# A change to a kernel

A Trainium2 kernel in raw Bass. Each change is traced through the code before it is run; then its result is given, and at the end why.

## The inputs

From the reference program:

~~~python
kernel_name = 'mk_macaron_d1_jaxref_r8_54efab'
_drawn_inputs = setup_inputs
def setup_inputs(seed: int=0):
    np.random.seed(seed)
    _w = jnp.asarray
    def _L0_attn_setup():
        import jax, jax.numpy as jnp
        import numpy as np
        B, S, D, H = (2, 256, 128, 16)
        HD = D // H
        def _rope_cos_sin(seq_len, head_dim, base=10000.0):
            i = jnp.arange(head_dim // 2, dtype=jnp.float32)
            theta = base ** (-2.0 * i / head_dim)
            m = jnp.arange(seq_len, dtype=jnp.float32)
            ang = jnp.outer(m, theta)
            return (jnp.cos(ang), jnp.sin(ang))
        def _apply_rope(x, cos, sin):
            xr = x[..., 0::2]
            xi = x[..., 1::2]
            c = cos[None, :, None, :]
            s = sin[None, :, None, :]
            out_r = xr * c - xi * s
            out_i = xr * s + xi * c
            return jnp.stack([out_r, out_i], axis=-1).reshape(x.shape)
        key = jax.random.key(seed)
        ks = jax.random.split(key, 7)
        sc = 1.0 / np.sqrt(D)
        return {'x': jax.random.normal(ks[0], (B, S, D), dtype=jnp.float32), 'wq_w': jax.random.normal(ks[1], (D, D), dtype=jnp.float32) * sc, 'wq_b': jax.random.normal(ks[2], (D,), dtype=jnp.float32) * 0.01, 'wk_w': jax.random.normal(ks[3], (D, D), dtype=jnp.float32) * sc, 'wk_b': jax.random.normal(ks[4], (D,), dtype=jnp.float32) * 0.01, 'wv_w': jax.random.normal(ks[5], (D, D), dtype=jnp.float32) * sc, 'wv_b': jax.random.normal(ks[6], (D,), dtype=jnp.float32) * 0.01}
    _L0_attn_in = _L0_attn_setup()
    def _L0_ffn_setup():
        import jax, jax.numpy as jnp
        import numpy as np
        key = jax.random.key(seed)
        k1, k2, k3, k4 = jax.random.split(key, 4)
        B, T, M = (4, 256, 128)
        E, F = (16, 512)
        x = jax.random.normal(k1, (B, T, M), dtype=jnp.float32) * 0.02
        Wg = jax.random.normal(k2, (M, E), dtype=jnp.float32) * 0.02
        w1 = jax.random.normal(k3, (E, M, F), dtype=jnp.float32) * 0.02
        w2 = jax.random.normal(k4, (E, F, M), dtype=jnp.float32) * 0.02
        return {'x': x, 'Wg': Wg, 'w1': w1, 'w2': w2}
    _L0_ffn_in = _L0_ffn_setup()
    _d = {'L0_attn_x': _L0_attn_in['x'], 'L0_attn_wq_w': _L0_attn_in['wq_w'], 'L0_attn_wq_b': _L0_attn_in['wq_b'], 'L0_attn_wk_w': _L0_attn_in['wk_w'], 'L0_attn_wk_b': _L0_attn_in['wk_b'], 'L0_attn_wv_w': _L0_attn_in['wv_w'], 'L0_attn_wv_b': _L0_attn_in['wv_b'], 'L0_ffn_Wg': _L0_ffn_in['Wg'], 'L0_ffn_w1': _L0_ffn_in['w1'], 'L0_ffn_w2': _L0_ffn_in['w2']}
    _x0 = _d['L0_attn_x']
    _d['L0_attn_x'] = jax.random.normal(jax.random.fold_in(jax.random.key(seed), 1), (8, 512, 128), dtype=_x0.dtype)
    del _x0
    return _d
def setup_inputs(seed=0):
    import zlib
    import numpy as np
    out = dict(_drawn_inputs(seed))
    spreads = {}
    factors = {'L0_attn_wq_b': 8.0,
     'L0_attn_wk_b': 8.0,
     'L0_attn_wv_b': 5.327,
     'L0_ffn_Wg': 8.0,
     'L0_ffn_w1': 8.0,
     'L0_ffn_w2': 8.0}
    for name, (base, spread) in spreads.items():
        noise = np.random.default_rng([zlib.crc32(name.encode()), seed]).standard_normal(out[name].shape)
        drawn = base * np.exp(spread * noise) if base else spread * noise
        out[name] = jnp.asarray(drawn.astype(out[name].dtype))
    for name, factor in factors.items():
        out[name] = (out[name] * factor).astype(out[name].dtype)
    return out
~~~

## The kernel

This version passes the check below. Parts that the changes do not touch are left out, as marked.

~~~python
from contextlib import ExitStack
import concourse.bass as bass
from concourse import mybir
ALU = mybir.AluOpType
ACT = mybir.ActivationFunctionType
AX = mybir.AxisListType
F32 = mybir.dt.float32
BF16 = mybir.dt.bfloat16
I32 = mybir.dt.int32
U32 = mybir.dt.uint32
P = 128
BATCH, SEQ, D = 8, 512, 128
TOKENS = BATCH * SEQ
TT = SEQ // P
EXPERTS, HID = 16, 512
CAP = TOKENS // EXPERTS
ST = CAP // P
FC = HID // P
ROW = D + 2 + EXPERTS
LOGITS = D + 2
EPS = 1e-5
NOWHERE = 1 << 20
UNROLL = 4
class Steps:
    def __init__(self, eng, sem, start=0):
        self.eng, self.sem, self.start, self.n = eng, sem, start, 0
    def did(self, instruction):
        instruction.then_inc(self.sem, 1)
        self.n += 1
    def settle(self):
        self.eng.wait_ge(self.sem, self.start + self.n)
STAGES = 2
TILES = TOKENS // P
GROUP = 8
GROUPS = TILES // GROUP
TABLE = 2
NO_ROW = TOKENS
HEADS, HEAD_DIM = 16, 8
QUADS = HEADS // 4
Q_PARTS = (0, 0, 0, 1, 2, 1)
K_PARTS = (1, 2, 0, 0, 0, 1)
SLOTS = len(Q_PARTS)
PARTS = 3
HALF_BANKS = (0, 2)
PART_SLOTS = (((0, 2, 1), (3, 5, 2), (4, 4, 1)),
              ((2, 4, 1), (0, 5, 5), (1, 1, 1)))
ROWS = SLOTS * HEAD_DIM
SHIFTS = 3
UNITS = 8
ALL_QUADS = BATCH * QUADS
# ... lines 51 to 59 stand in the diff
                         expert_iota, token_number, out):
    SCALE = 1.0 / float(HEAD_DIM) ** 0.5
    with ExitStack() as ctx:
        def sb(name, shape, dt):
            return ctx.enter_context(nc.sbuf_tensor(name, shape, dt))
        def sem(name):
            return ctx.enter_context(nc.semaphore(name))
        y_rows = nc.dram_tensor("y_rows", (TOKENS + 1, D), F32).ap()
        slots = nc.dram_tensor("slots", (TOKENS, ROW), F32).ap()
        ident = sb("ident", [P, P], F32)
        counters = sb("counters", [P, 2, P], BF16)
        iota_e = sb("iota_e", [P, EXPERTS], F32)
        iota_low = sb("iota_low", [P, EXPERTS], F32)
        numbers = sb("numbers", [P, TOKENS // P], I32)
        wg_sb = sb("wg_sb", [P, EXPERTS], F32)
        wg_centred = sb("wg_centred", [P, EXPERTS], F32)
        averaging = sb("averaging", [P, P], F32)
        w2_sb = sb("w2_sb", [P, EXPERTS, FC, D], F32)
        w1_ring = sb("w1_ring", [P, UNROLL, HID], F32)
        stage = sb("stage", [P, STAGES, TT, ROW], F32)
        xn_t = sb("xn_t", [P, 2, SEQ], F32)
        minus_half = sb("minus_half", [P, TT], F32)
        top = sb("top", [P, TT], F32)
        tied = sb("tied", [P, TT, EXPERTS], F32)
        first = sb("first", [P, TT], F32)
        apart = sb("apart", [P, TT, EXPERTS], F32)
        onehot = sb("onehot", [P, TT, EXPERTS], BF16)
        place = sb("place", [P, TT, EXPERTS], F32)
        carry = sb("carry", [P, EXPERTS], F32)
        loc = sb("loc", [P, TT], F32)
        base = sb("base", [P, TT], F32)
        over = sb("over", [P, TT], F32)
        dest = sb("dest", [P, STAGES, TT], I32)
        all_stats = sb("all_stats", [P, GROUP, 6], F32)
        all_moments = sb("all_moments", [P, GROUP, 2], F32)
        all_spread = sb("all_spread", [P, TILES], F32)
        all_rstd = sb("all_rstd", [P, TILES], F32)
        all_minus_half = sb("all_minus_half", [P, GROUP], F32)
        group_top = sb("group_top", [P, GROUP], F32)
        all_below = sb("all_below", [P, TILES, EXPERTS], F32)
        group_tied = sb("group_tied", [P, GROUP, EXPERTS], F32)
        group_onehot = sb("group_onehot", [P, 2, GROUP, EXPERTS], BF16)
        group_scaled = sb("group_scaled", [P, GROUP, EXPERTS], F32)
        group_exp = sb("group_exp", [P, GROUP, EXPERTS], F32)
        group_place = sb("group_place", [P, GROUP, EXPERTS], F32)
        group_sum = sb("group_sum", [P, GROUP], F32)
        weight_of = sb("weight_of", [P, TILES], F32)
        all_first = sb("all_first", [P, TILES], F32)
        all_loc = sb("all_loc", [P, TILES], F32)
        group_base = sb("group_base", [P, GROUP], F32)
        group_over = sb("group_over", [P, GROUP], F32)
        y_row_of = sb("y_row_of", [P, TILES], I32)
        token_parts = sb("token_parts", [P, TILES, TABLE], BF16)
        int_iota = sb("int_iota", [P, CAP], I32)
        place_iota = sb("place_iota", [P, CAP], BF16)
# ... lines 115 to 130 left out
        psum = ctx.enter_context(nc.psum_tensor("psum", [P, 8, 512], F32))
# ... lines 132 to 228 left out
        neg_max = sb("neg_max", [P, 2, 2, UNITS], F32)
        shift_rest = sb("shift_rest", [P, 2, UNITS], F32)
        shift_parts = sb("shift_parts", [P, 2, 2, SHIFTS, UNITS], BF16)
        shift_t = sb("shift_t", [2 * SHIFTS * UNITS, P], BF16)
# ... lines 233 to 278 left out
        prep_kept = sem("prep_kept")
# ... lines 280 to 289 left out
        def keep_array_busy(pe, count, bank):
            for _ in range(count):
                nc.tensor.matmul(psum[:, bank, 0:2 * P], counters[:, 0, :], counters[:, :, :].rearrange("p a b -> p (a b)"),
                                 start=True, stop=True)
# ... lines 294 to 348 left out
        def choose_group(dve, steps, g):
            logits = psum[:, 4 + g % 2, 0:GROUP * EXPERTS].rearrange("p (t e) -> p t e", e=EXPERTS)
# ... lines 351 to 353 left out
            steps.did(nc.vector.tensor_reduce(group_top[:, :], logits, AX.X, ALU.max))
            steps.settle()
            nc.vector.tensor_tensor(below_of, logits, group_top[:, :].unsqueeze(2).broadcast_to([P, GROUP, EXPERTS]),
# ... lines 357 to 585 left out
        def wait_slots(dve, n):
            k, turn = n % UNROLL, n % EXPERTS // UNROLL
            if n < EXPERTS:
                dve.wait_ge(slots_gathered[k], 16 * ST * (turn + 1))
            else:
                dve.wait_ge(slots_loaded[k], 16 * (turn + 1))
        def wait_rows(dve, n):
            k, turn = n % UNROLL, n % EXPERTS // UNROLL
            if n >= EXPERTS and turn > 0:
                dve.wait_ge(rows_written[k], 16 * ST * turn)
            elif n >= UNROLL:
                dve.wait_ge(y_written[k], 16 * (turn if n < EXPERTS else EXPERTS // UNROLL))
# ... lines 598 to 733 left out
                if n in (1, 3, 5, 7):
                    find_y_rows(pool, n // 2)
                if n in (4, 6, 8, 10):
                    invert_group(pool, n // 2 - 2)
                    scale_group(pool, n // 2 - 2)
        def pool_experts(pool):
            first, last = EXPERTS, 2 * EXPERTS
            for n in range(first, first + 3):
                invert_slot_deviation(pool, n, n % UNROLL)
            for n in range(first, last):
                if n + 3 < last:
                    invert_slot_deviation(pool, n + 3, (n + 3) % UNROLL)
                scatter_rows(pool, n)
        def pe_experts(pe, layer):
            first, last = layer * EXPERTS, (layer + 1) * EXPERTS
            turn_slots(pe, first, 0)
            expert_in(pe, first, first + 1)
            for n in range(first, last):
                if n + 1 < last:
                    expert_in(pe, n + 1)
                expert_out(pe, n, n + 2 < last)
        def act_experts(act, layer):
            first, last = layer * EXPERTS, (layer + 1) * EXPERTS
            keep_slots_turned(act, first, 0)
            rectify_part(act, first, 0, 0)
            keep_slots_turned(act, first + 1, 1)
            rectify_part(act, first, 0, 2)
            if layer == 1:
                slot_exponentials(act, first)
                slot_exponentials(act, first + 1)
            for n in range(first, last):
                if n + 1 < last:
                    rectify(act, n + 1, (n + 1) % UNROLL)
                if n + 2 < last:
                    keep_slots_turned(act, n + 2, (n + 2) % UNROLL)
                if layer == 1 and n + 2 < last:
                    slot_exponentials(act, n + 2)
                if n in (5, 7, 9, 11):
                    group_exponentials(act, (n - 5) // 2)
        def dve_experts(dve, layer):
            first, last = layer * EXPERTS, (layer + 1) * EXPERTS
            for n in range(first, first + 2):
                measure_slots(dve, n)
                centre_slots(dve, n, n % UNROLL)
            for n in range(first, last):
                if n + 2 < last:
                    measure_slots(dve, n + 2)
                    dve.wait_ge(slot_xn_t_placed, n + 1)
                    centre_slots(dve, n + 2, (n + 2) % UNROLL)
                if layer == 0:
                    if n < 3 * (GROUPS - 1):
                        measure_piece(dve, n // 3 + 1, n % 3)
                    keep_expert(dve, n)
                    if n in (6, 8, 10, 12):
                        weigh_group(dve, n // 2 - 3)
# ... lines 789 to 801 stand in the diff
        def ring_bank(item):
            return 2 + 2 * (RING_AT[item] % 3)
        def wait_ring(pe, item):
            if RING_AT[item] >= 3:
                kind, q, j = RING_ORDER[RING_AT[item] - 3]
                pe.wait_ge(scores_used if kind == "scores" else max_used, q * UNITS + j + 1)
        def batch_bench(b):
            uses = {}
            for g in range(QUADS):
                if b * QUADS + g + 1 < ALL_QUADS:
                    uses[g * UNITS + SHIFT_AT] = ("shift", b * QUADS + g + 1)
            if b > 0:
                uses[USES_AT["sums of before"]] = ("sums", 2 * b - 1)
            uses[USES_AT["sums"]] = ("sums", 2 * b)
            if b + 2 < BATCH:
                for c in (0, 2):
                    uses[USES_AT["project%d" % c]] = ("project", b + 2, c)
                uses |= {USES_AT["turn"]: ("turn", b + 2), USES_AT["v"]: ("v", b + 2)}
            if b > 0:
                for kind in ("tokens", "logits", "counts"):
                    uses[USES_AT[kind]] = (kind, b - 1)
            return {divmod(at, UNITS): use for at, use in uses.items()}
        def bench_order():
            order = [(("turn", 1), 0)] + [(("project", 1, c), (c + 1) % 2) for c in range(4)] + [(("v", 1), 1)]
            order.append((("shift", 0), 0))
            for b in range(BATCH):
                uses = batch_bench(b)
                for g in range(QUADS):
                    q = b * QUADS + g
                    for j in range(UNITS):
                        pair = q // 2
                        if (g, j) in uses:
                            order.append((uses[g, j], pair % 2 if g % 2 == 0 and j < 2 else (pair + 1) % 2))
                        if g % 2 == 0 and j == 2:
                            order.append((("weighed", pair), pair % 2))
            order += [((kind, n), 0) for kind, n in (("sums", ALL_PAIRS - 1), ("tokens", BATCH - 1),
                                                     ("logits", BATCH - 1), ("counts", BATCH - 1))]
            return order
        def bench_done(what):
            kind, n = what[:2]
            if kind == "weighed":
                return o_kept, n + 1
            if kind == "shift":
                return shift_kept, n + 1
            if kind == "sums":
                return (sums_ready, n + 1) if n < ALL_PAIRS - 1 else (attended_ready, ALL_QUADS)
            if kind == "tokens":
                return xn_t_ready, n + 1
            if kind == "logits":
                return below_ready, n + 1
            if kind == "counts":
                return carry_ready, n + 2
            return prep_kept, kept_before(n) + (1 if kind == "turn" else prepared_of(n) if kind == "v"
                                                else projection_at(n, what[-1]))
        BENCH_ORDER = bench_order()
        BENCH = dict(BENCH_ORDER)
        BENCH |= {("turn", 0): 2, ("v", 0): 7} | {("project", 0, c): 3 + c for c in range(4)}
# ... lines 859 to 944 left out
        def rotate_placed(dve, c, side):
            at = 2 * c + side
            dve.wait_ge(prep_placed, 2 + at)
            nc.vector.scalar_tensor_tensor(proj[:, at, :], psum[:, BENCH["project", 0, at], :], bias_sb[:, at:at + 1],
# ... lines 949 to 999 left out
        def kept_before(n):
            return 0 if n == 0 else 2 + sum(prepared_of(m) for m in range(1, n))
        def projection_at(n, c):
            return 2 + (c if n < 2 else c // 2)
        def prep_turn(pe, n):
            pe.wait_ge(prep_xn_ready, n)
            wait_bench(pe, ("turn", n))
            for t in range(TT):
                i = nc.tensor.transpose(psum[:, BENCH["turn", n], t * P:(t + 1) * P], prep_xn[:, t, :], ident[:, :])
            i.then_inc(prep_placed, 1)
        def prep_keep_turned(act, n):
            act.wait_ge(prep_placed, placed_before(n) + 1)
            nc.scalar.copy(prep_xn_t[:, :], psum[:, BENCH["turn", n], :]).then_inc(prep_kept, 1)
        def project(pe, n, c):
            pe.wait_ge(prep_kept, kept_before(n) + 1)
            wait_bench(pe, ("project", n, c))
            w = (wq_sb, wk_sb)[c // 2][:, c % 2, :]
            nc.tensor.matmul(psum[:, BENCH["project", n, c], :], w, prep_xn_t[:, :], start=True, stop=True
                             ).then_inc(prep_placed, 1)
        def keep_projection(act, n, c):
# ... lines 1020 to 1022 left out
            nc.scalar.activation(proj[:, c, :], psum[:, BENCH["project", n, c], :], ACT.Identity,
                                 bias=bias_sb[:, c:c + 1]).then_inc(prep_kept, 1)
        def project_v(pe, n):
            pe.wait_ge(prep_kept, kept_before(n) + 1)
            wait_bench(pe, ("v", n))
            for t in range(TT):
                i = nc.tensor.matmul(psum[:, BENCH["v", n], t * D:(t + 1) * D], prep_xn_t[:, t * P:(t + 1) * P],
                                     wv_sb[:, :], start=True, stop=True)
            i.then_inc(prep_placed, 1)
        def keep_v(act, n):
# ... lines 1033 to 1035 left out
            nc.scalar.copy(v_flat[:, n % 3, :, :], psum[:, BENCH["v", n], :].rearrange("p (t d) -> p t d", t=TT)
                           ).then_inc(prep_kept, 1)
        def rotate_by(eng, unit, n, c, side):
            if n >= 2:
                eng.wait_ge(swapped[c], (n - 1) * 4 * 16)
            else:
                eng.wait_ge(prep_kept, kept_before(n) + projection_at(n, 2 * c + side))
# ... lines 1043 to 1083 left out
        def swap_partners(eng, n, c):
            eng.wait_ge(prep_kept, kept_before(n) + projection_at(n, 2 * c))
            for at in range(4):
                eng.dma_start(proj[at::4, 2 * c + 1, :], proj[at ^ 2::4, 2 * c, :]).then_inc(swapped[c], 16)
        def load_side(eng, q, c):
            n, g = divmod(q, QUADS)
            eng.wait_ge(parts_written[c], (n + 1) * 16 * PARTS)
            if q >= QUADS:
                eng.wait_ge(scores_placed, (q - QUADS + 1) * UNITS)
# ... lines 1093 to 1101 left out
        def fill_v(pool, q):
            n, g = divmod(q, QUADS)
            pool.wait_ge(prep_kept, kept_before(n + 1))
# ... lines 1105 to 1111 left out
        def max_pair(pe, q, j):
            n, g = divmod(q, QUADS)
            pair, tile = divmod(j, TT)
            if j == 0:
                pe.wait_ge(quad_loaded[g], (n + 1) * 64)
            wait_ring(pe, ("max", q, j))
            for par in range(2):
                rows = slice(64 * par, 64 * par + ROWS)
                i = nc.tensor.matmul(psum[:, ring_bank(("max", q, j)) + par, :],
                                     q_ring[rows, g, pair, tile * P:(tile + 1) * P], k_ring[rows, g, pair, :],
                                     start=True, stop=True)
            i.then_inc(max_placed, 1)
        def take_max(dve, q, j):
            bank = ring_bank(("max", q, j))
            if j == 0 and q >= 2:
                dve.wait_ge(shift_ready, q - 1)
            dve.wait_ge(max_placed, q * UNITS + j + 1)
            nc.vector.tensor_reduce(neg_max[:, q % 2, :, j], psum[:, bank:bank + 2, :], AX.X, ALU.max,
                                    negate=True).then_inc(max_used, 1)
        def split_shift(pool, q):
            largest, parts_of = neg_max[:, q % 2, :, :], shift_parts[:, q % 2, :, :, :]
            pool.wait_ge(max_used, (q + 1) * UNITS)
# ... lines 1134 to 1144 left out
        def turn_shift(pe, q):
            pe.wait_ge(shift_ready, q + 1)
            wait_bench(pe, ("shift", q))
            nc.tensor.matmul(psum[0:2 * SHIFTS * UNITS, BENCH["shift", q], 0:P],
                             shift_parts[:, q % 2, :, :, :].rearrange("p a i j -> p (a i j)"), ident_bf[:, :],
                             start=True, stop=True).then_inc(shift_placed, 1)
        def keep_shift(act, q):
# ... lines 1152 to 1154 left out
            nc.scalar.copy(shift_t[:, :], psum[0:2 * SHIFTS * UNITS, BENCH["shift", q], 0:P]).then_inc(shift_kept, 1)
        def load_shift_side(eng, q, par):
            eng.wait_ge(shift_kept, q + 1)
            first = 64 * par + ROWS
            eng.dma_start(q_ring[first:first + SHIFTS, q % QUADS, :, :],
                          shift_t[par * SHIFTS * UNITS:(par + 1) * SHIFTS * UNITS, :]).then_inc(shift_loaded, 16)
# ... lines 1161 to 1163 left out
        def score_pair(pe, q, j):
            g = q % QUADS
            tile, pair = divmod(j, 2)
# ... lines 1167 to 1175 left out
        def exponential(act, q, j):
            tile, pair = divmod(j, 2)
            bank = ring_bank(("scores", q, j))
            act.wait_ge(scores_placed, q * UNITS + j + 1)
            nc.scalar.activation(probs[:, tile, 2 * pair:2 * pair + 2, :], psum[:, bank:bank + 2, :], ACT.Exp, scale=SCALE
                                 ).then_inc(scores_used, 1)
        def weigh(pe, q, tile, half):
            pair, odd = divmod(q, 2)
# ... lines 1184 to 1187 left out
            if half == 0:
                pe.wait_ge(scores_used, q * UNITS + 2 * tile + 2)
# ... lines 1190 to 1200 left out
        def turn_sums(pe, pair):
            pe.wait_ge(o_kept, pair + 1)
            wait_bench(pe, ("sums", pair))
            for t in range(TT):
                i = nc.tensor.transpose(psum[:, BENCH["sums", pair], t * P:(t + 1) * P], out_t[:, t * P:(t + 1) * P],
                                        ident[:, :])
            i.then_inc(o_turned, 1)
        def turned_sums(pair):
            return psum[:, BENCH["sums", pair], :].rearrange("p (n c) -> p n c", c=32)
# ... lines 1210 to 1216 left out
            nc.scalar.copy(sums_kept[:, pair % 2, :, :], turned_sums(pair)[:, :, 0:PAIR_COLS]).then_inc(sums_ready, 1)
        def invert_sums(dve, pair):
            dve.wait_ge(sums_ready, pair + 1)
            nc.vector.reciprocal(weight[:, pair % 2, :, :], sums_kept[:, pair % 2, :, HEAD_DIM::HEAD_DIM + 1]
                                 ).then_inc(weight_ready, 1)
        def divide(pool, pair):
            pool.wait_ge(weight_ready, pair + 1)
            if pair % 2 == 0 and pair > 0:
                pool.wait_ge(x2_ready, pair // 2)
            for odd in range(2):
                first = odd * (HEAD_DIM + 1)
                nc.gpsimd.tensor_tensor(
                    attended_of(2 * pair + odd),
                    sums_kept[:, pair % 2, :, first:first + HEAD_DIM].rearrange("p (t h) d -> p t h d", t=TT),
                    weight[:, pair % 2, :, odd].rearrange("p (t h) -> p t h", t=TT).unsqueeze(3)
                    .broadcast_to([P, TT, 4, HEAD_DIM]), ALU.mult).then_inc(attended_ready, 1)
        def divide_last(dve, pair):
            dve.wait_ge(o_turned, pair + 1)
            nc.vector.reciprocal(weight[:, pair % 2, :, :], turned_sums(pair)[:, :, HEAD_DIM:PAIR_COLS:HEAD_DIM + 1]
                                 ).then_inc(weight_ready, 1)
            dve.wait_ge(weight_ready, pair + 1)
            dve.wait_ge(attended_ready, 2 * pair)
            for odd in range(2):
                first = odd * (HEAD_DIM + 1)
                nc.vector.tensor_tensor(
                    attended_of(2 * pair + odd),
                    turned_sums(pair)[:, :, first:first + HEAD_DIM].rearrange("p (t h) d -> p t h d", t=TT),
                    weight[:, pair % 2, :, odd].rearrange("p (t h) -> p t h", t=TT).unsqueeze(3)
                    .broadcast_to([P, TT, 4, HEAD_DIM]), ALU.mult).then_inc(attended_ready, 1)
        def wait_residual(eng, b, quads):
            eng.wait_ge(attended_ready, b * QUADS + quads)
            if b >= 2:
                eng.wait_ge(dispatched[b % 2], 16 * TT * (b // 2))
            if b > 0:
                eng.wait_ge(x2_passed, b * 16)
        def add_residual(eng, unit, b):
            wait_residual(eng, b, QUADS)
            unit.tensor_tensor(stage[:, b % 2, :, 0:D], x1_rows[:, b % 4, :, :], attended[:, :, :], ALU.add
                               ).then_inc(x2_ready, 1)
        def add_early_residual(pool, b):
            wait_residual(pool, b, 2)
            nc.gpsimd.tensor_tensor(stage[:, b % 2, :, 0:D // 2], x1_rows[:, b % 4, :, 0:D // 2],
                                    attended[:, :, 0:D // 2], ALU.add).then_inc(early_residual, 1)
        def add_late_residual(dve, b):
            wait_residual(dve, b, QUADS)
            dve.wait_ge(early_residual, 1)
            nc.vector.tensor_tensor(stage[:, b % 2, :, D // 2:D], x1_rows[:, b % 4, :, D // 2:],
                                    attended[:, :, D // 2:], ALU.add).then_inc(x2_ready, 1)
        def pass_x2(sp, b):
            sp.wait_ge(x2_ready, b + 1)
            sp.dma_start(out[b * SEQ:(b + 1) * SEQ, :].rearrange("(t p) d -> p t d", p=P), stage[:, b % 2, :, 0:D]
                         ).then_inc(x2_passed, 16)
        def pe_batch(pe, b):
            uses = batch_bench(b)
            for g in range(QUADS):
# ... lines 1272 to 1279 stand in the diff
                            turn_shift(pe, n)
                        elif kind == "sums":
                            turn_sums(pe, n)
                        elif kind == "turn":
                            prep_turn(pe, n)
                        elif kind == "project":
                            project(pe, n, uses[g, j][2])
                        elif kind == "v":
                            project_v(pe, n)
                        else:
                            wait_bench(pe, uses[g, j])
                            bank = BENCH[uses[g, j]]
                            if kind == "tokens":
                                turn_tokens(pe, n, n % 2, bank)
                            elif kind == "logits":
                                gate_logits(pe, n, n % 2, bank)
                            else:
                                count_places(pe, n, bank)
                    if j >= 2:
                        weigh(pe, q, (j - 2) // 2, j % 2)
                    elif q > 0:
                        weigh(pe, q - 1, TT - 1, j)
        def act_batch(act, b):
            uses = batch_bench(b)
            for g in range(QUADS):
                q = b * QUADS + g
                for j in range(UNITS):
                    exponential(act, q, j)
                    if g % 2 == 0 and j == 1 and q > 0:
                        keep_sums(act, q // 2 - 1)
                    if (g, j) in uses:
                        kind, n = uses[g, j][:2]
                        if kind == "shift":
                            keep_shift(act, n)
                        elif kind == "sums":
                            keep_turned_sums(act, n)
                        elif kind == "turn":
                            prep_keep_turned(act, n)
                        elif kind == "project":
                            keep_projection(act, n, uses[g, j][2])
                        elif kind == "v":
                            keep_v(act, n)
                        elif kind == "tokens":
                            keep_turned(act, n, n % 2, BENCH[uses[g, j]])
        def dve_batch(dve, b):
            r = b - 1
            for g in range(QUADS):
# ... lines 1327 to 1334 stand in the diff
                        invert_sums(dve, 2 * b)
                    if b + 2 < BATCH:
                        if at == STEPS_AT["measure first"]:
                            prep_measure_half(dve, b + 2, 0)
                        if at == STEPS_AT["measure second"]:
                            prep_measure_half(dve, b + 2, 1)
                        if at == STEPS_AT["aggregate"]:
                            prep_aggregate(dve, b + 2)
                    if b > 0:
                        if at == STEPS_AT["top"]:
                            take_top(dve, r, BENCH["logits", r])
                        if at == STEPS_AT["below"]:
                            keep_below(dve, r, r % 2, BENCH["logits", r])
                        if at == STEPS_AT["first"]:
                            take_first(dve, r)
                        if at == STEPS_AT["place"]:
                            take_places(dve, r, BENCH["counts", r])
                        if at == STEPS_AT["loc"]:
                            take_loc(dve, r)
        def pool_batch(pool, b):
            q, r = b * QUADS, b - 1
            split_shift(pool, q + 1)
            if b > 0:
                fill_v(pool, q + 3)
            if b + 2 < BATCH:
                prep_invert(pool, b + 2)
                prep_normalize_tile(pool, nc.gpsimd, b + 2, 0)
                prep_normalize_tile(pool, nc.gpsimd, b + 2, 1)
                prep_normalize_tile(pool, nc.gpsimd, b + 2, 2)
                prep_normalize_tile(pool, nc.gpsimd, b + 2, 3)
            if b + 3 < BATCH:
                gather_y_next(pool, b + 3, 0)
                gather_y_next(pool, b + 3, 1)
            if b > 0:
                divide(pool, 2 * b - 1)
            if b + 3 < BATCH:
                gather_y_next(pool, b + 3, 2)
            if b > 0:
                add_residual(pool, nc.gpsimd, r)
            if b + 3 < BATCH:
                gather_y_next(pool, b + 3, 3)
            split_shift(pool, q + 2)
            if b + 1 < BATCH:
                fill_v(pool, q + 4)
            if 2 <= b < BATCH - 1:
                scatter_token_tile(pool, r - 1, (r - 1) % 2, 0)
            if b + 3 < BATCH:
                weigh_y(pool, b + 3)
            if 2 <= b < BATCH - 1:
                scatter_token_tile(pool, r - 1, (r - 1) % 2, 1)
            if b + 3 < BATCH:
                add_y(pool, b + 3)
            if 2 <= b < BATCH - 1:
                scatter_token_tile(pool, r - 1, (r - 1) % 2, 2)
                scatter_token_tile(pool, r - 1, (r - 1) % 2, 3)
# ... lines 1390 to 1432 left out
        def sp_batch(sp, b):
            for g in range(QUADS):
# ... lines 1435 to 1437 left out
                if QUADS <= q + 3 < ALL_QUADS:
                    load_quad(sp, q + 3)
                if q + 1 < ALL_QUADS:
# ... lines 1441 to 1444 left out
                if b + 2 < BATCH and g * UNITS <= USES_AT["project0"] < (g + 1) * UNITS:
                    swap_partners(sp, b + 2, 0)
                if b + 2 < BATCH and g * UNITS <= USES_AT["project2"] < (g + 1) * UNITS:
# ... lines 1448 to 1454 left out
        LAST_QUAD = ALL_QUADS - 1
# ... lines 1456 to 1549 left out
            rotate(pool, nc.gpsimd, 1, 1)
            split(pool, nc.gpsimd, 1, 1)
            attend_all(pool, pool_batch)
            scatter_tokens(pool, LAST_ROUTED, LAST_ROUTED % 2)
            pool.wait_ge(x2_passed, 16 * BATCH)
            pool_experts(pool)
        @block.vector
        def _(dve):
            nc.vector.memset(averaging[:, :], 1.0 / P).then_inc(averaging_ready, 1)
            nc.vector.memset(carry[:, :], 0.0).then_inc(carried_clear, 1)
            nc.vector.memset(k_ring[:, :, :, :], 1.0).then_inc(ring_cleared, 1)
            for odd in range(2):
                ones = odd * (HEAD_DIM + 1) + HEAD_DIM
                nc.vector.memset(v_ring[:, odd::2, :, :, ones:ones + 1], 1.0)
                if odd:
                    nc.vector.memset(v_ring[:, odd::2, :, :, 0:HEAD_DIM + 1], 0.0)
                i = nc.vector.memset(v_ring[:, odd::2, :, :, ones + 1:], 0.0)
            i.then_inc(ring_cleared, 1)
            dve.wait_ge(consts_loaded, 16 * len(routing_constants))
            dve.wait_ge(carried_clear, 1)
            dve.wait_ge(iotas_ready, 2)
            steps = Steps(dve, group_step)
            for piece in range(3):
                measure_piece(dve, 0, piece)
            centre_gate(dve)
            for g in range(0, GROUPS, 2):
                choose_group(dve, steps, g)
                choose_group(dve, steps, g + 1)
                place_group(dve, steps, g)
                place_group(dve, steps, g + 1)
            read_table(dve)
            nc.vector.memset(carry[:, :], 0.0).then_inc(carry_ready, 1)
            nc.vector.tensor_copy(ident_bf[:, :], ident[:, :])
            dve_experts(dve, 0)
            steps = Steps(dve, half_step)
            steps.did(add_half(dve, 0))
            steps.settle()
            measure_half(dve, steps, 0)
            add_half(dve, 1).then_inc(x1_ready, 1)
            dve.wait_ge(x1_ready, 1)
            measure_half(dve, steps, 1)
            normalize_half(dve, 0).then_inc(half_xn_ready, 1)
            normalize_half(dve, 1).then_inc(half_xn_ready, 1)
            dve.wait_ge(weights_loaded, 16 * len(attention_constants))
            rotate_placed(dve, 0, 0)
            rotate_placed(dve, 0, 1)
            add_rotated(dve, 0)
            rotate_placed(dve, 1, 0)
            take_rest(dve, nc.vector, 0, 0)
            rotate_placed(dve, 1, 1)
            keep_third_part(dve, nc.vector, 0, 0)
            add_rotated(dve, 1)
            split(dve, nc.vector, 0, 1)
            add_first_y(dve, 1)
            prep_measure_half(dve, 1, 0)
# ... lines 1605 to 1613 stand in the diff
            s = (BATCH - 1) % 2
            take_top(dve, LAST_ROUTED, BENCH["logits", BATCH - 1])
            keep_below(dve, LAST_ROUTED, s, BENCH["logits", BATCH - 1])
            mark_tied(dve, nc.vector, LAST_ROUTED, s)
            take_first(dve, LAST_ROUTED)
            mark_expert(dve, nc.vector, LAST_ROUTED)
            take_places(dve, LAST_ROUTED, BENCH["counts", BATCH - 1])
            mask_places(dve, nc.vector, LAST_ROUTED)
            take_loc(dve, LAST_ROUTED)
            aim(dve, nc.vector, LAST_ROUTED, s, BATCH - 1)
            dve_experts(dve, 1)
        @block.scalar
        def _(act):
            for dst, src in routing_constants:
                act.dma_start(dst, src).then_inc(consts_loaded, 16)
            for g in range(GROUPS):
                keep_group(act, g)
                load_w2(act, g)
            clear_slots(act)
            act_experts(act, 0)
            act.wait_ge(weights_loaded, 16 * len(attention_constants))
            keep_half_turned(act, 0)
            keep_half_turned(act, 1).then_inc(prep_kept, 1)
            keep_first_part(act, nc.scalar.copy, 0, 0)
            keep_second_part(act, nc.scalar.copy, 0, 0)
            keep_v(act, 0)
            act.wait_ge(ring_cleared, 2)
            write_parts(act, 0, 1)
            load_side(act, 0, 1)
            prep_keep_turned(act, 1)
            for c in range(4):
                keep_projection(act, 1, c)
            keep_v(act, 1)
            keep_shift(act, 0)
            load_shift_side(act, 0, 1)
            attend_all(act, act_batch)
            keep_sums(act, ALL_PAIRS - 1)
            keep_turned(act, LAST_ROUTED, (BATCH - 1) % 2, BENCH["tokens", BATCH - 1])
            act_experts(act, 1)
        @block.tensor
        def _(pe):
            pe.wait_ge(consts_loaded, 16 * len(routing_constants))
            average_gate(pe)
            turn_group(pe, 0)
            turn_group(pe, 1)
            pe.wait_ge(wg_ready, 1)
            group_logits(pe, 0)
            group_logits(pe, 1)
            count_group(pe, 0)
            turn_group(pe, 2)
            count_group(pe, 1)
            group_logits(pe, 2)
            turn_group(pe, 3)
            add_to_table(pe, 0)
            group_logits(pe, 3)
            count_group(pe, 2)
            add_to_table(pe, 1)
            count_group(pe, 3)
            add_to_table(pe, 2)
            add_to_table(pe, 3)
            keep_array_busy(pe, 48, 0)
            pe_experts(pe, 0)
            keep_array_busy(pe, 112, 0)
            pe.wait_ge(weights_loaded, 16 * len(attention_constants))
            turn_half(pe, 0).then_inc(half_placed, 1)
            turn_half(pe, 1).then_inc(prep_placed, 1)
            for c in range(4):
                project(pe, 0, c)
            project_v(pe, 0)
            keep_array_busy(pe, 115, 0)
            pe.wait_ge(ring_cleared, 2)
# ... lines 1685 to 1702 stand in the diff
            keep_array_busy(pe, 4, 2)
            turn_sums(pe, ALL_PAIRS - 1)
            s = (BATCH - 1) % 2
            keep_array_busy(pe, 14, 2)
            wait_bench(pe, ("tokens", BATCH - 1))
            turn_tokens(pe, LAST_ROUTED, s, BENCH["tokens", BATCH - 1])
            keep_array_busy(pe, 4, 2)
            gate_logits(pe, LAST_ROUTED, s, BENCH["logits", BATCH - 1])
            keep_array_busy(pe, 16, 2)
            wait_bench(pe, ("counts", BATCH - 1))
            count_places(pe, LAST_ROUTED, BENCH["counts", BATCH - 1])
            keep_array_busy(pe, 110, 2)
            pe_experts(pe, 1)
def kernel(L0_attn_x, L0_attn_wq_w, L0_attn_wq_b, L0_attn_wk_w, L0_attn_wk_b, L0_attn_wv_w, L0_attn_wv_b,
           L0_ffn_Wg, L0_ffn_w1, L0_ffn_w2):
    import ml_dtypes
    import numpy as np
    import concourse.bacc as bacc
    from concourse.bass_utils import run_bass_kernel_spmd
    quad, par, feat, pair = np.meshgrid(np.arange(QUADS), np.arange(2), np.arange(HEAD_DIM), np.arange(2),
                                        indexing="ij")
    order = ((4 * quad + 2 * pair + par) * HEAD_DIM + feat).reshape(-1)
    partner = order ^ 1
    feature = feat.reshape(-1)
    theta = np.float32(10000.0) ** (np.float32(-2.0) * np.arange(HEAD_DIM // 2, dtype=np.float32)
                                    / np.float32(HEAD_DIM))
    angle = np.outer(np.arange(SEQ, dtype=np.float32), theta.astype(np.float32)).astype(np.float32)
    cosine = np.cos(angle).T[feature // 2]
    sine = np.sin(angle).T[feature // 2] * np.where(feature % 2 == 0, -1.0, 1.0)[:, None]
    a = np.asarray
    arrays = {
        "x": a(L0_attn_x).reshape(TOKENS, D),
        "wq_t": np.stack([a(L0_attn_wq_w)[order].T, a(L0_attn_wq_w)[partner].T], axis=1),
        "wk_t": np.stack([a(L0_attn_wk_w)[order].T, a(L0_attn_wk_w)[partner].T], axis=1),
        "wv_t": a(L0_attn_wv_w).T,
        "qk_bias": np.stack([a(L0_attn_wq_b)[order], a(L0_attn_wq_b)[partner],
                             a(L0_attn_wk_b)[order], a(L0_attn_wk_b)[partner]], axis=1),
        "v_bias": a(L0_attn_wv_b).reshape(1, D),
        "wg": a(L0_ffn_Wg),
        "w1": a(L0_ffn_w1),
        "w2": a(L0_ffn_w2),
        "rope": np.stack([cosine, sine], axis=1).astype(np.float32),
        "identity": np.eye(P, dtype=np.float32),
        "count_mats": np.stack([np.triu(np.ones((P, P)), 1), np.ones((P, P))], axis=1).astype(ml_dtypes.bfloat16),
        "expert_iota": np.stack([np.tile(np.arange(EXPERTS), (P, 1)), np.tile(np.arange(EXPERTS) - EXPERTS, (P, 1))]
                                ).astype(np.float32),
        "token_number": np.arange(TOKENS, dtype=np.int32).reshape(-1, P).T,
    }
    arrays = {name: np.ascontiguousarray(v) for name, v in arrays.items()}
    nc = bacc.Bacc("TRN2", target_bir_lowering=False, num_devices=1)
    args = [nc.dram_tensor(name, v.shape, mybir.dt.from_np(v.dtype), kind="ExternalInput").ap()
            for name, v in arrays.items()]
    out = nc.dram_tensor("out", (TOKENS, D), F32, kind="ExternalOutput").ap()
    macaron_block_kernel(nc, *args, out)
    r = run_bass_kernel_spmd(nc, [arrays], core_ids=[0])
    return r.results[0]["out"].reshape(BATCH, SEQ, D)
~~~

## The check

Each version is built for the chip and then run in the instruction-level simulator with its race detector on. The run must end, and the outputs must be finite and agree with the reference within bounds. A version can fail by a data race, a semaphore race, a deadlock, NaN or inf, wrong values, a read of memory that it has not written, or a refusal by the build. The simulator fills memory that was never written with NaN and refuses most reads of bytes that still belong to an earlier tile.

## Change 1, to the kernel above

~~~diff
--- before.py
+++ after.py
@@ -51,9 +51,10 @@
 ALL_PAIRS = ALL_QUADS // 2
 PAIR_COLS = 2 * (HEAD_DIM + 1)
 PREPARED, PREPARED_LATER = 6, 4
-SHIFT_AT = 3
-USES_AT = {"turn": 5, "project0": 6, "project2": 20, "v": 31,
-           "sums of before": 2, "sums": 24, "tokens": 12, "logits": 17, "counts": 23}
+LEAD = 15
+SHIFT_AT = 4
+USES_AT = {"turn": 5, "project0": 6, "project2": 21, "v": 31,
+           "sums of before": 2, "sums": 24, "tokens": 13, "logits": 17, "counts": 23}
 STEPS_AT = {"measure first": 0, "measure second": 0, "aggregate": 0, "invert before": 2, "invert": 25,
             "top": 17, "below": 17, "first": 20, "place": 22, "loc": 25}
 def macaron_block_kernel(nc, x, wq_t, wk_t, wv_t, qk_bias, v_bias, wg, w1, w2, rope, identity, count_mats,
@@ -789,13 +790,15 @@
                 else:
                     weigh_slots(dve, n)
                     add_expert(dve, n)
+        def ahead(q, j):
+            return divmod(q * UNITS + j + LEAD, UNITS)
         def ring_order():
-            order = [("max", q, j) for q in range(2) for j in range(UNITS)]
+            order = [("max", *divmod(u, UNITS)) for u in range(LEAD)]
             for q in range(ALL_QUADS):
                 for j in range(UNITS):
                     order.append(("scores", q, j))
-                    if q + 2 < ALL_QUADS:
-                        order.append(("max", q + 2, j))
+                    if ahead(q, j)[0] < ALL_QUADS:
+                        order.append(("max", *ahead(q, j)))
             return order
         RING_ORDER = ring_order()
         RING_AT = {item: at for at, item in enumerate(RING_ORDER)}
@@ -1272,8 +1275,8 @@
                 q = b * QUADS + g
                 for j in range(UNITS):
                     score_pair(pe, q, j)
-                    if q + 2 < ALL_QUADS:
-                        max_pair(pe, q + 2, j)
+                    if ahead(q, j)[0] < ALL_QUADS:
+                        max_pair(pe, *ahead(q, j))
                     if (g, j) in uses:
                         kind, n = uses[g, j][:2]
                         if kind == "shift":
@@ -1327,8 +1330,8 @@
                 q = b * QUADS + g
                 for j in range(UNITS):
                     at = g * UNITS + j
-                    if q + 2 < ALL_QUADS:
-                        take_max(dve, q + 2, j)
+                    if ahead(q, j)[0] < ALL_QUADS:
+                        take_max(dve, *ahead(q, j))
                     if b > 0 and at == STEPS_AT["invert before"]:
                         invert_sums(dve, 2 * b - 1)
                     if at == STEPS_AT["invert"]:
@@ -1605,9 +1608,8 @@
             prep_measure_half(dve, 1, 1)
             prep_aggregate(dve, 1)
             prep_normalize(dve, nc.vector, 1)
-            for q in range(2):
-                for j in range(UNITS):
-                    take_max(dve, q, j)
+            for u in range(LEAD):
+                take_max(dve, *divmod(u, UNITS))
             attend_all(dve, dve_batch)
             divide_last(dve, ALL_PAIRS - 1)
             add_late_residual(dve, BATCH - 1)
@@ -1685,18 +1687,18 @@
             pe.wait_ge(prep_kept, kept_before(1))
             pe.wait_ge(sides_rotated, 4)
             prep_turn(pe, 1)
-            for q in range(2):
-                for j in range(UNITS):
-                    max_pair(pe, q, j)
-                    if (q, j) in ((0, 2), (0, 3), (0, 4), (0, 5)):
-                        project(pe, 1, j - 2)
-                    if (q, j) == (0, 6):
-                        project_v(pe, 1)
-                    if (q, j) == (1, 1):
-                        turn_shift(pe, 0)
-                        pe.wait_ge(prep_kept, kept_before(2))
-                    if q == 1 and j > 0:
-                        keep_array_busy(pe, 4, 1)
+            for u in range(LEAD):
+                q, j = divmod(u, UNITS)
+                max_pair(pe, q, j)
+                if (q, j) in ((0, 2), (0, 3), (0, 4), (0, 5)):
+                    project(pe, 1, j - 2)
+                if (q, j) == (0, 6):
+                    project_v(pe, 1)
+                if (q, j) == (1, 1):
+                    turn_shift(pe, 0)
+                    pe.wait_ge(prep_kept, kept_before(2))
+                if q == 1 and j > 0:
+                    keep_array_busy(pe, 4, 1)
             attend_all(pe, pe_batch)
             for half in range(2):
                 weigh(pe, LAST_QUAD, TT - 1, half)
~~~

### Trace

1. The diff, hunk by hunk.
   - Constants: adds `LEAD = 15`. `SHIFT_AT` goes from 3 to 4, `project2` from 20 to 21, `tokens` from 12 to 13.
   - `ahead` and `ring_order`: the maxima run 15 units before the scores instead of 16. This touches PSUM banks 2 to 7 through `RING_AT`.
   - `pe_batch`: `max_pair(pe, *ahead(q, j))`; semaphores `max_placed`, `quad_loaded`.
   - `dve_batch`: `take_max` likewise; `neg_max`, `max_used`.
   - Vector prelude: 15 `take_max` instead of 16.
   - Tensor prelude: 15 `max_pair` with the same side work; bank 1 for `keep_array_busy`.

2. Do the new slots collide in `batch_bench`, whose dictionary would silently drop one? Shifts now sit at 4, 12, 20, 28. The others are 2, 5, 6, 13, 17, 21, 23, 24, 31. All are distinct. The old shift slots 3, 11, 19, 27 with tokens 12 and project2 20 gave the same relative order. The moves stay within their quad and on the same side of `j < 2` (4 to 7, 12, 13, 20, 21 have j at least 4), so the bank picks and `BENCH_ORDER` come out the same as before. `wait_bench` therefore names the same predecessors. `sp_batch` tests `project2` against 16..23, and 21 is still in g = 2.

3. Does the order of instructions on PE match `RING_ORDER`? The list is max units 0..14 at positions 0..14, then for step s (s = 8q + j) scores at 15+2s and max unit 15+s at 16+2s. PE issues the prelude's 15, then `score_pair` and `max_pair(*ahead)`, in that order. Step 0 gives max (1,7), step 1 gives (2,0), step 240 gives unit 255 = (31,7), and step 241 gives q = 32 and is skipped. There are 15+256+241 = 512 items. Each of the 256 max units is issued exactly once; DVE uses the same formula and guard.

4. Are the ring waits right at the seam? A bank pair is `2 + 2 * (at % 3)`, so its earlier user is position at−3.
   - scores 0 at 15 waits for 12 = max unit 12; max unit 15 at 16 waits for 13 = unit 13.
   - scores 1 at 17 waits for unit 14; max unit 16 at 18 waits for scores 0.
   - In the middle, scores s waits for max of step s−2 and max of step s waits for scores s−1, as in the old layout.
   - At the end, position 511 is scores 255 and waits for 508, also scores.

   `max_used` and `scores_used` get one increment per unit, by DVE and ACT in unit order, so `q * UNITS + j + 1` identifies the wanted item. The banks are ordered.

5. Is bank 2 safe for the `keep_array_busy(pe, 4, 2)` after the attention? Position 510 has remainder 0, so bank 2 holds scores 254. `weigh(pe, LAST_QUAD, TT - 1, 0)` waits for `scores_used` at 31·8+8 = 256 before that. This closes it.

6. `neg_max[:, q % 2]` has two copies. `take_max(2,0)` now comes at step 1 and waits `shift_ready` ≥ 1, which is `split_shift(0)`. Generally (q,0) waits for split q−2. `split_shift(q)` waits for `max_used` (q+1)·8, all eight units. Both directions hold.

7. `shift_parts[q % 2]`: `split_shift(q)` writes what `turn_shift(q-2)` read. Its own waits are left out in part, but `max_used` of (q,7) already proves PE reached step 8(q−1), while `turn_shift(q-2)` is at 8(q−3)+4. Matmuls complete in program order on PE, as the Trainium skill says in its TensorE page, so the read is finished. For q = 2, the turn of shift 0 is in the prelude.

8. Does `turn_shift(q+1)` at (q,4) get its input? Max (q+1,7) is unit 8q+15, issued at step 8q = (q,0), four steps before. Then DVE, `split_shift(q+1)`, `turn_shift`. PE waits `shift_ready` ≥ q+2. The chain goes forward. Had `SHIFT_AT` been below 0 of the quad it would have locked, but it is not. In the prelude, `turn_shift(pe, 0)` at (1,1) needs units 0..7 only, all issued.

9. The q_ring shift rows 48..50 (+64) are written by `load_shift_side(q)` after `shift_kept` q+1, which follows `turn_shift(q)` at 8(q−1)+4, past the scores of q−4. `max_pair` reads only `64 * par` to `+ ROWS`, so its new place does not touch those rows. The body rows are rewritten by `load_side` after `scores_placed` of q−4, and the maxima of q−4 precede its scores on PE.

10. Is there a deadlock because Pool's splits become ready one step later? `split_shift(q+1..q+4)` of a batch needed steps −1, 7, 15, 23; now 0, 8, 16, 24. The question is what PE, DVE or ACT does between the old max and the new one that needs Pool work queued behind the split.
    - DVE: `STEPS_AT` has 0, 2, 17, 20, 22, 25. `take_max` comes first in step 0; nothing lies at 31, 7, 15 or 23.
    - PE at 7 and 15: no bench use, only `weigh` of an already started quad. At 31: `v`, which needs `prep_kept` and the bank of an earlier shift, both from ACT. At 23: `counts`, which may need Pool's `mark_expert`, in the lines left out.

11. The `counts` case is the sharp one: if Pool put `mark_expert` after `split_shift(q+4)`, PE would stop at 23 before the max of 24. The printed order on DVE decides it. `take_places` is at step 22, before `take_max` of step 23, and consumes the counts. So even in the old kernel the split that needed step 23's max could not run until the counts were done. Whatever the counts need from Pool must therefore already precede that split, or the passing version would have hung. The order carries over, so no cycle arises.

12. PE also meets `score_pair` of (q+1,0) before the max of step 8(q+1). That score needs shift q+1, whose split needed only step 8q and stands before `split_shift(q+2)` on Pool. Likewise its `weigh` begins two units later. The scores cannot wait for a split that waits for them.

13. DVE `take_places` at 22 waits for PE's `counts` at 23. PE needs for that max of step 21 (scores 23) and scores 22 (max 23); DVE has done step 22's `take_max` already. It moves. `take_top` at 17 waits for logits at 17, with tokens at 13 in front.

14. Prelude side work: `keep_array_busy` in bank 1 still runs only after `kept_before(2)`, and the ACT copy of shift 0 is in bank 0. `max_pair(1,7)` had no attached action but one warm-up call, so dropping it loses no signal. DVE takes (1,7) as its first act of batch 0; Pool's `split_shift(1)` waits for `max_used` 16, reached there. `quad_loaded` is awaited at every j = 0, still met by u = 0 and 8 and later by `ahead`.

15. `project2` at 21: `prep_kept` counts depend on ACT's order turn, project0, project2, v, which is unchanged because `act_batch` reads the same `uses`. The SP swap then waits for it; max (4(b+2),0) comes only at step 32b+49, so its loading has room.

16. Weighing: no fault found. The riskiest new piece is Pool's split waiting for a later max, across `counts` at 23; `take_places` at 22 in front of DVE's next `take_max` closes it. The remaining doubt is Pool, SP and `attend_all` lines that are left out. The forecast is that the version passes.

Verdict before the run: it passes the check (chance of passing: 90 in 100).

### Result

The version passed the check. It also gave the right result on a Trainium2 chip.

## Why change 1 passed

A near version deadlocked:

~~~text
DeadlockException: Deadlock detected!
simulate(): machine quiescent with 12 timeline(s) still parked — deadlock:
  Core 0: ACT waits for PE, PE waits for SP, SP waits for ACT.
  Core 0: ACT is stuck at I-4274 (Activation, kernel.py:1183): scores_placed (Sem240) is 24 and must be >= 25. PE I-6284 (Matmult, kernel.py:1175) would add 1, but comes 2 instructions after I-6282, where PE is stuck; 231 more instructions would add to it.
  Core 0: PE is stuck at I-6282 (EventSemaphore, just before kernel.py:1175): shift_loaded (Sem233) is 96 and must be >= 128. SP I-211 (DMACopy, kernel.py:1162) would add 16, but SP is stuck at it; 57 more instructions would add to it.
[cut]
~~~

From that version to this one:

~~~diff
--- before.py
+++ after.py
@@ -54,6 +54,6 @@
 LEAD = 15
 SHIFT_AT = 4
-USES_AT = {"turn": 5, "project0": 6, "project2": 20, "v": 31,
-           "sums of before": 2, "sums": 24, "tokens": 12, "logits": 17, "counts": 23}
+USES_AT = {"turn": 5, "project0": 6, "project2": 21, "v": 31,
+           "sums of before": 2, "sums": 24, "tokens": 13, "logits": 17, "counts": 23}
 STEPS_AT = {"measure first": 0, "measure second": 0, "aggregate": 0, "invert before": 2, "invert": 25,
             "top": 17, "below": 17, "first": 20, "place": 22, "loc": 25}
~~~

The place where this could most easily have broken is `batch_bench`. Its `uses` is a dictionary keyed by step, and a later assignment silently replaces an earlier one. With `SHIFT_AT = 4` the four shifts of a batch take keys 4, 12, 20 and 28. The change moves `"project2": 21` and `"tokens": 13`, so the nine other keys (2, 5, 6, 13, 17, 21, 23, 24, 31) miss all four.

The near version kept `"project2": 20` and `"tokens": 12`. In batch 0, g = 2 first sets `uses[20] = ("shift", 3)`, then the project loop overwrites it. PE and ACT both read `uses`, so neither `turn_shift(pe, 3)` nor `keep_shift(act, 3)` is ever issued.

The message fits: `scores_placed` is 24, three quads of 8. `shift_loaded` is 96, 32 for each of three quads, where 128 is needed. SP is stuck at the DMA for the fourth: `load_shift_side` has `eng.wait_ge(shift_kept, q + 1)`, which is 4 for q = 3, and only `keep_shift` of quads 0, 1 and 2 had run; SP's call of `load_shift_side` is left out. ACT, the engine that would raise it, waits for score 25 from PE. The tokens collision at 12 would drop shift 6 in batch 1; not run.

The rule, one use per key, comes from the code. For the shorter lead, `ring_order`, `pe_batch` and `dve_batch` share `ahead`.

The trace in hindsight. The forecast was right. Step 2 decided it: it asked whether the dictionary "would silently drop one" and listed shifts at 4, 12, 20, 28 against the other keys, which is exactly what the near version gets wrong. Step 16 ranked the Pool split across `counts` as riskiest instead; the near run failed at the keys. The counts recount correctly: 512 ring items, unit 255 at step 240, scores 254 in bank 2. Step 11 leaned on Pool lines left out, inferring the place of `mark_expert` from the old version having run; the pass settles that no deadlock arises there in the simulator, and the separate chip run gave the right result.

To carry over. When a change moves slots in a schedule held as a dictionary keyed by step, list every key each batch writes and check that no two are equal, since an overwritten use drops its instructions on every engine that reads that dictionary.
